# A change to a kernel

A Trainium2 kernel in raw Bass. Each change is traced through the code before it is run; then its result is given, and at the end why.

## The inputs

From the reference program:

~~~python
kernel_name = 'mk_early_fusion_d1_tok_img1024_r4_4797b3'
~~~

The reference program's inputs, by name, type and shape:

~~~text
x: float32 [16, 3, 96, 96]
txt: float32 [16, 128, 256]
L0_tok_W_lin: float32 [256, 768]
L0_tok_b_lin: float32 [256]
L0_tok_class_token: float32 [1, 1, 256]
L0_tok_position_embeddings: float32 [1, 37, 256]
L0_attn_Wq: float32 [256, 256]
L0_attn_Wk: float32 [256, 64]
L0_attn_Wv: float32 [256, 64]
L0_attn_Wo: float32 [256, 256]
L0_ffn_w1: float32 [1024, 256]
L0_ffn_conv_w: float32 [1024, 1, 3]
L0_ffn_conv_b: float32 [1024]
L0_ffn_w2: float32 [256, 1024]
~~~

## The kernel

This version passes the check below. Parts that the changes do not touch are left out, as marked.

~~~python
import numpy as np
from contextlib import ExitStack
import concourse.bass as bass
from concourse import mybir
F32 = mybir.dt.float32
BF16 = mybir.dt.bfloat16
F32R = mybir.dt.float32r
U16 = mybir.dt.uint16
ALU = mybir.AluOpType
ACT = mybir.ActivationFunctionType
AX = mybir.AxisListType
B = 16
CH, IMG, PATCH = 3, 96, 16
GRID = IMG // PATCH
NPATCH = GRID * GRID
TXT = 128
SEQ = 1 + NPATCH + TXT
D = 256
HQ, HKV, HD = 16, 4, 16
REP = HQ // HKV
HALF_WINDOW = 32
HID = 1024
LN_EPS = 1e-5
QMAX = 127.0
CLIP_MIN = 1e-5
PAIRS = B // 2
T = 2 * SEQ
NT = 3
TT = T // NT
KD = D // 128
MH = HID // 128
QB = 30
NB = T // QB
QP = REP * QB
KW = QB + 2 * HALF_WINDOW
SLOTS = 4
GROUPS = [range(g, min(g + SLOTS, NB)) for g in range(0, NB, SLOTS)]
VSTRIDE = 2 * HD
QK = HKV * HD
QGROUPS = REP + 1
KROWS = 2 * CH * PATCH
HALFP = PATCH // 2
NTOK = B * NPATCH
TOKT = -(-NTOK // 128)
LAST_TOK = NTOK - 128 * (TOKT - 1)
MAGIC = 12582912.0
NEG = -1e30
def key_start(j):
    return min(max(QB * j - HALF_WINDOW, 0), T - KW)
C_ID = 0
C_SEL = C_ID + 128
C_ROPE = C_SEL + HKV
C_KVM = C_ROPE + NT * 2 * HD
C_ONE = C_KVM + HKV
C_END = C_ONE + 128
STEP = 12
EMBED, NORM1 = 0, 1
TURN_XN, PROJECT_QK, ROPE = 2, 3, 3
TURN_Q = 9
PROJECT_V = (10, 12)
V_SPLIT = 8
SCORES = STEP
TURN_P, CONTEXT = SCORES + 1, SCORES + 2
CTX_END = [CONTEXT + js[-1] for js in GROUPS]
PICK = [t + 1 for t in CTX_END]
TURN_INV = [t + 1 for t in PICK]
PROJECT_OUT = TURN_INV[-1] + 1
NORM2 = PROJECT_OUT + 1
TURN_XQ = NORM2 + 3
UP = TURN_XQ + 1
TURN_Y, SILU = UP + 2, UP + 3
SCALES2 = SILU + MH
DOWN = SCALES2 + 1
class Counts:
    def __init__(self, eng, n, loads=1):
        self.eng, self.n, self.per_load, self.known, self.older = eng, n, 16 * loads, {}, None
    def value(self, factor, less=0):
        if isinstance(self.n, int):
            return self.n * factor - less
        if (factor, less) not in self.known:
            if less:
                self.known[factor, less] = self.eng.snap(self.value(factor) - less)
            else:
                self.known[factor, less] = self.eng.snap(self.n * factor if factor > 1 else self.n)
        return self.known[factor, less]
    @property
    def pair(self):
        return self.value(1)
    @property
    def dma(self):
        return self.value(16)
    @property
    def loads(self):
        return self.value(self.per_load)
    def block(self, j):
        return self.value(NB, NB - 1 - j)
    def tile(self, m):
        return self.value(MH, MH - 1 - m)
def in_flight(eng, pairs, loads=1):
    ages = [None if n is None else Counts(eng, n, loads) for n in pairs]
    for young, old in zip(ages, ages[1:]):
        if young is not None:
            young.older = old
    return ages
def due(ages, slot, start, count=1):
    times = [(n, slot + STEP * age - start) for age, n in enumerate(ages) if n is not None]
    return [(n, k) for n, k in times if 0 <= k < count]
def run_pairs(eng, step, loads=1):
    step(in_flight(eng, [1], loads))
    step(in_flight(eng, [2, 1], loads))
    step(in_flight(eng, [3, 2, 1], loads))
    with eng.Fori(1, PAIRS - 2) as i:
        step(in_flight(eng, [i + 3, i + 2, i + 1, i], loads))
    step(in_flight(eng, [None, PAIRS, PAIRS - 1, PAIRS - 2], loads))
    step(in_flight(eng, [None, None, PAIRS, PAIRS - 1], loads))
    step(in_flight(eng, [None, None, None, PAIRS], loads))
# ... lines 117 to 141 left out
def build(nc, x, txt, w_lin, b_lin, cls, pos, wq, wk, wv, wo, w1, conv_w, conv_b, w2, consts, maskbits, out):
    with ExitStack() as ctx:
        def sb(name, shape, dt=F32):
            return ctx.enter_context(nc.sbuf_tensor(name, shape, dt))
        def sem(name):
            return ctx.enter_context(nc.semaphore(name))
        def sems(name, n):
            return [sem(f"{name}{k}") for k in range(n)]
        tok_dram = nc.dram_tensor("tok_scratch", (NTOK, D), F32, kind="Internal").ap()
# ... lines 151 to 190 left out
        shared = sb("shared", [128, B * GRID * IMG + HALFP])
# ... lines 192 to 223 left out
        mv2 = sb("mv2", [TT, NT, 2])
        ve2 = sb("ve2", [TT, NT])
        rs2 = sb("rs2", [TT, NT])
        xn2 = sb("xn2", [TT, NT, D])
        am1 = sb("am1", [TT, 4, NT])
# ... lines 229 to 235 left out
        th, at = carve(shared, at, TT, [2, NT * 128])
        g, at = carve(shared, at, TT, [NT, HID])
        gr, at = carve(shared, at, TT, [HID])
        gq, at = carve(shared, at, TT, [NT, HID], BF16)
        osb, at = carve(shared, at, TT, [NT, D])
        am2 = sb("am2", [TT, 5, NT])
        gqT = sb("gqT", [128, 2, MH * TT], BF16)
        banks = [ctx.enter_context(nc.psum_tensor(f"bank{k}", [128, 512], F32)) for k in range(8)]
        S_BANK, PT_BANK, C_BANK, N_BANK, F_BANK, Z_BANK, YT_BANK, G_BANK = banks
        consts_in, maskbits_in, wts_in, wo_in, w12_in, wlin_in, img_in, cls_in, tok_out = (sem(s) for s in (
            "consts_in", "maskbits_in", "wts_in", "wo_in", "w12_in", "wlin_in", "img_in", "cls_in", "tok_out"))
        zeroed = sem("zeroed")
        identb_made = sem("identb_made")
        wl_turned, wl_kept = sem("wl_turned"), sem("wl_kept")
        tok_summed, tok_kept = sem("tok_summed"), sem("tok_kept")
        w_absed, w_sumall, w_scaled, w_ternary, w_turned, w_kept = (sem(s) for s in (
            "w_absed", "w_sumall", "w_scaled", "w_ternary", "w_turned", "w_kept"))
        setup_chain = sem("setup_chain")
        hin_loaded, embedded = sem("hin_loaded"), sem("embedded")
        h0_young_in, h0_in, h1_old_in = sem("h0_young_in"), sem("h0_in"), sem("h1_old_in")
        stats1, aggr1, var1, rstd1, xn_made = sem("stats1"), sem("aggr1"), sem("var1"), sem("rstd1"), sem("xn_made")
        xnT_turned, xnT_kept = sems("xnT_turned", KD), sems("xnT_kept", KD)
        qk_done, qk_kept, q_split = sems("qk_done", NT), sems("qk_kept", NT), sems("q_split", NT)
        rope_parts, roped, q_high = (sems(s, NT) for s in ("rope_parts", "roped", "q_high"))
        v_done, v_kept = sems("v_done", 2), sems("v_kept", 2)
        qT_turned, qT_kept = sems("qT_turned", 2 * NT), sems("qT_kept", 2 * NT)
        kT_turned, kbd_kept = sem("kT_turned"), sem("kbd_kept")
        scored, maxed, shifted, exped, p_turned, pT_kept = (sem(s) for s in (
            "scored", "maxed", "shifted", "exped", "p_turned", "pT_kept"))
        NG = len(GROUPS)
        ctx_done, ctx_kept = sems("ctx_done", NG), sems("ctx_kept", NG)
        sums_picked, sums_inv, inv_spread, inv_turned, ctx_normed = (sems(s, NG) for s in (
            "sums_picked", "sums_inv", "inv_spread", "inv_turned", "ctx_normed"))
        wo_done, h1_made = sems("wo_done", NT), sems("h1_made", NT)
        stats2, aggr2, var2, rstd2, xn2_made = sem("stats2"), sem("aggr2"), sem("var2"), sem("rstd2"), sem("xn2_made")
        max1, clip1, inv1, scale1, diag_made = sem("max1"), sem("clip1"), sem("inv1"), sem("scale1"), sem("diag_made")
        x_rounded, xq_made = sems("x_rounded", NT), sem("xq_made")
        xqT_turned, xqT_kept, sT_done, sT_kept = sem("xqT_turned"), sem("xqT_kept"), sem("sT_done"), sem("sT_kept")
        up_done, dequanted, mid_tap, left_tap, conv_done, y_turned, tanhed, silued = (sem(s) for s in (
            "up_done", "dequanted", "mid_tap", "left_tap", "conv_done", "y_turned", "tanhed", "silued"))
        max2, clip2, inv2, scale2 = sem("max2"), sem("clip2"), sem("inv2"), sem("scale2")
        g_rounded, gq_made = sems("g_rounded", NT), sems("gq_made", NT)
# ... lines 278 to 280 left out
        LOADS_PER_PAIR = 6
        WEIGHT_LOADS = KD * REP + 4
# ... lines 283 to 289 left out
        def wait_apart(eng, semaphore, value):
            eng.wait_ge(zeroed, 1)
            eng.wait_ge(semaphore, value)
        block = ctx.enter_context(nc.Block())
        @block.sync
        def _(sp):
# ... lines 296 to 315 left out
            sp.sem_inc(stored, 16)
            def load(i):
                parts = [
                    (hin[txt0:TT, 0, :], txt_v[i, 0, 0:n00, :]),
# ... lines 320 to 329 left out
            def step(ages, nxt):
                young, att, ffn, leaving = (ages + [None] * 3)[:4]
                if nxt is not None:
                    sp.wait_ge(embedded, young.pair)
                    load(nxt)
                if att is not None:
                    if ffn is not None:
                        sp.wait_ge(h1_made[NT - 1], ffn.pair)
                    sp.wait_ge(h0_young_in, att.dma)
                    sp.dma_start(h0[:, :, :], h0_young[:, :, :]).then_inc(h0_in, 16)
                if young is not None:
                    sp.wait_ge(embedded, young.pair)
                    if att is not None:
                        sp.wait_ge(h0_in, att.dma)
                    sp.dma_start(h0_young[:, :, :], emb[:, :, :]).then_inc(h0_young_in, 16)
                if ffn is not None:
                    sp.wait_ge(h1_made[NT - 1], ffn.pair)
                    if leaving is not None:
                        sp.wait_ge(ffn_added[NT - 1], leaving.pair)
                    sp.dma_start(h1_old[:, :, :], h1[:, :, :]).then_inc(h1_old_in, 16)
                if leaving is not None:
                    sp.wait_ge(ffn_added[NT - 1], leaving.pair)
                    sp.dma_start(out_v[leaving.pair - 1], osb[:, :, :]).then_inc(stored, 16)
# ... lines 353 to 360 left out
        def _(pool):
# ... lines 362 to 386 left out
            def embed(n):
                pool.wait_ge(hin_loaded, n.loads)
                if n.older is not None:
                    pool.wait_ge(h0_young_in, n.older.dma)
                nc.gpsimd.tensor_tensor(emb[:, :, :], hin[:, :, :], base[:, :, :], ALU.add).then_inc(embedded, 1)
            def rstd(n, var, ve, rs, done):
                pool.wait_ge(var, n.pair)
                nc.gpsimd.tensor_tensor(rs[:, :], ve[:, :], half_neg[:, :], ALU.pow).then_inc(done, 1)
            def rope(n, t):
                heads = HQ + HKV
                pool.wait_ge(qk_kept[t], n.pair)
                if t:
                    pool.wait_ge(q_split[t - 1], n.pair)
# ... lines 400 to 417 left out
            def quant_x(n):
                wait_apart(pool, scale1, n.pair)
                for t in range(NT):
                    nc.gpsimd.tensor_scalar(xr[:, t, :], xn2[:, t, :], am1[:, 2, t:t + 1], MAGIC,
                                            ALU.mult, ALU.add).then_inc(x_rounded[t], 1)
                for t in range(NT):
                    wait_apart(pool, x_rounded[t], n.pair)
                    o = nc.gpsimd.tensor_scalar(xq[:, t, :], xr[:, t, :], -MAGIC, 1.0, ALU.add, ALU.mult)
                o.then_inc(xq_made, 1)
            def quant_g(n, t):
                wait_apart(pool, scale2, n.pair)
                if t:
                    pool.wait_ge(gq_made[t - 1], n.pair)
                nc.gpsimd.tensor_scalar(gr, g[:, t, :], am2[:, 2, t:t + 1], MAGIC,
                                        ALU.mult, ALU.add).then_inc(g_rounded[t], 1)
                wait_apart(pool, g_rounded[t], n.pair)
                nc.gpsimd.tensor_scalar(gq[:, t, :], gr, -MAGIC, 1.0,
                                        ALU.add, ALU.mult).then_inc(gq_made[t], 1)
            def spread_inv(n, k):
                cnt = len(GROUPS[k])
                pool.wait_ge(sums_inv[k], n.pair)
                nc.gpsimd.tensor_tensor(
                    rx[:, k % 2, 0:cnt, :].rearrange("p j (k v) -> p (j k) v", k=HKV),
                    rcp[:, k % 2, 0:cnt * HKV].unsqueeze(2).to_broadcast([QP, cnt * HKV, VSTRIDE]),
                    ones[0:QP, 0:1].unsqueeze(2).to_broadcast([QP, cnt * HKV, VSTRIDE]),
                    ALU.mult).then_inc(inv_spread[k], 1)
            def step(ages):
                for s in range(STEP):
                    for n, _ in due(ages, s, EMBED):
                        embed(n)
                        rstd(n, var1, ve1, rs1, rstd1)
                    for n, _ in due(ages, s, NORM2 + 1):
                        rstd(n, var2, ve2, rs2, rstd2)
                    for n, _ in due(ages, s, NORM2 + 2):
                        quant_x(n)
                    for k in range(NG):
                        for n, _ in due(ages, s, PICK[k]):
                            spread_inv(n, k)
                    for n, t in due(ages, s, SCALES2, NT):
                        quant_g(n, t)
                    for n, t in due(ages, s, ROPE, NT):
                        rope(n, t)
            run_pairs(pool, step, LOADS_PER_PAIR)
        @block.scalar
        def _(act):
            for s in range(4):
# ... lines 464 to 467 left out
            for s in range(4):
                act.wait_ge(w_turned, s + 1)
                src = banks[4 + s][:, :].bitcast(BF16)
                if s < 2:
                    dst = w1T[:, s, :]
                else:
                    t = s - 2
                    dst = w2T[:, :, t * 128:(t + 1) * 128]
                    src = src.rearrange("p (m d) -> p m d", m=MH)
                nc.scalar.copy(dst, src).then_inc(w_kept, 1)
            act.wait_ge(wts_in, 16 * WEIGHT_LOADS)
            act.wait_ge(zeroed, 3)
            def keep_xnT(n, k):
                act.wait_ge(xnT_turned[k], n.pair)
                nc.scalar.copy(xnT[:, k, :], F_BANK[:, 0:T]).then_inc(xnT_kept[k], 1)
            def keep_qk(n, t):
                act.wait_ge(qk_done[t], n.pair)
                nc.scalar.copy(qk[:, t, :], F_BANK[0:TT, 0:QGROUPS * QK]).then_inc(qk_kept[t], 1)
            def keep_v(n, part):
                j0, j1 = ((0, V_SPLIT), (V_SPLIT, NB))[part]
                act.wait_ge(v_done[part], n.pair)
                nc.scalar.copy(vw[:, j0:j1, :, 0:HD],
                               F_BANK[0:KW, 0:(j1 - j0) * QK].rearrange("p (j k h) -> p j k h", k=HKV, h=HD)
                               ).then_inc(v_kept[part], 1)
            def keep_q(n, load):
                t, dst = load // 2, (q_hl, q_lh)[load % 2]
                act.wait_ge(qT_turned[load], n.pair)
                nc.scalar.copy(dst[:, t * TT:(t + 1) * TT, :].bitcast(F32R),
                               F_BANK[:, 0:REP * TT].rearrange("p (r c) -> p c r", r=REP)
                               ).then_inc(qT_kept[load], 1)
            def keep_k(n):
                act.wait_ge(kT_turned, n.pair)
                for kv in range(HKV):
                    o = nc.scalar.activation(kbd[:, kv, :].bitcast(F32R), F_BANK[:, 0:T], ACT.Copy,
                                             scale=kvmask[:, kv:kv + 1])
                o.then_inc(kbd_kept, 1)
            def keep_mid(n):
                act.wait_ge(sT_done, n.pair)
                nc.scalar.copy(sT[:, :], YT_BANK[:, 0:T]).then_inc(sT_kept, 1)
                act.wait_ge(xqT_turned, n.pair)
                nc.scalar.copy(xqT[:, :, :],
                               Z_BANK[:, :].bitcast(BF16)[:, 0:KD * T].rearrange("p (k c) -> p k c", k=KD)
                               ).then_inc(xqT_kept, 1)
            def mid(n, m):
                act.wait_ge(dequanted, n.tile(m))
                nc.scalar.activation(u[:, m % 4, :].rearrange("p (b s) -> p b s", b=2), hp[:, m % 4, :, 1:SEQ + 1],
                                     ACT.Identity, bias=cb[:, m:m + 1], scale=cw[:, m, 1:2]).then_inc(mid_tap, 1)
            def tanh(n, m):
                act.wait_ge(y_turned, n.tile(m))
                if m >= 2:
                    act.wait_ge(silued, n.tile(m - 2))
                nc.scalar.activation(th[:, m % 2, :], YT_BANK[0:TT, 0:NT * 128], ACT.Tanh,
                                     scale=0.5).then_inc(tanhed, 1)
            def exp(n, j):
                act.wait_ge(shifted, n.block(j))
                if j >= 3:
                    act.wait_ge(p_turned, n.block(j - 3))
                nc.scalar.activation(pr[:, j % 3, :], sm[:, j % 3, :], ACT.Exp,
                                     scale=HD ** -0.5).then_inc(exped, 1)
            def keep_pT(n, j):
                act.wait_ge(p_turned, n.block(j))
                nc.scalar.copy(pT[:, j % 3, :], PT_BANK[0:KW, 0:HKV * QP]).then_inc(pT_kept, 1)
            def keep_ctx(n, k):
                js = GROUPS[k]
                act.wait_ge(ctx_done[k], n.pair)
                nc.scalar.copy(ctxT[:, js[0] * QB:(js[-1] + 1) * QB, :],
                               C_BANK[:, 0:len(js) * QP].rearrange("p (q r) -> p q r", r=REP)).then_inc(ctx_kept[k], 1)
            def keep_gqT(n, t):
                act.wait_ge(gqT_turned[t], n.pair)
                if t == 2:
                    act.wait_ge(down_done[0], n.pair)
                nc.scalar.copy(gqT[:, t % 2, :], G_BANK[:, :].bitcast(BF16)[:, 0:MH * TT]).then_inc(gqT_kept[t], 1)
            def step(ages):
                for s in range(STEP):
                    for n, j in due(ages, s, SCORES + 1, NB):
                        exp(n, j)
                    for n, _ in due(ages, s, TURN_XN):
                        keep_xnT(n, 0)
                    for n, t in due(ages, s, PROJECT_QK, 2):
                        keep_qk(n, 0) if t == 0 else keep_qk(n, 2)
                    for n, t in due(ages, s, TURN_Q, NT):
                        keep_q(n, 2 * t)
                    for n, t in due(ages, s, DOWN, NT):
                        keep_gqT(n, t)
                    for n, m in due(ages, s, TURN_Y, MH):
                        tanh(n, m)
                    for n, t in due(ages, s, TURN_Q, NT):
                        keep_q(n, 2 * t + 1)
                    for n, _ in due(ages, s, TURN_XN):
                        keep_xnT(n, 1)
                    for n, _ in due(ages, s, PROJECT_QK):
                        keep_qk(n, 1)
                    for n, j in due(ages, s, TURN_P, NB):
                        keep_pT(n, j)
                    for n, _ in due(ages, s, TURN_Q + 2):
                        keep_k(n)
                    for part in range(2):
                        for n, _ in due(ages, s, PROJECT_V[part]):
                            keep_v(n, part)
                    for n, _ in due(ages, s, TURN_XQ):
                        keep_mid(n)
                    for n, m in due(ages, s, UP, MH):
                        mid(n, m)
                    for k in range(NG):
                        for n, _ in due(ages, s, CTX_END[k]):
                            keep_ctx(n, k)
            run_pairs(act, step)
        @block.vector
        def _(dve):
            link_count = [0]
            def link(o):
                link_count[0] += 1
                o.then_inc(setup_chain, 1)
                dve.wait_ge(setup_chain, link_count[0])
# ... lines 582 to 614 left out
            def norm1(n):
                dve.wait_ge(rstd1, n.pair)
                for t in range(NT):
                    o = nc.vector.tensor_scalar(xn[:, t, :], emb[:, t, :], mv1[:, t, 0:1], rs1[:, t:t + 1],
                                                ALU.subtract, ALU.mult)
                o.then_inc(xn_made, 1)
            def norm2(n):
                dve.wait_ge(rstd2, n.pair)
                for t in range(NT):
                    o = nc.vector.tensor_scalar(xn2[:, t, :], h1[:, t, :], mv2[:, t, 0:1], rs2[:, t:t + 1],
                                                ALU.subtract, ALU.mult)
                o.then_inc(xn2_made, 1)
                dve.wait_ge(xn2_made, n.pair)
                nc.vector.tensor_reduce(am1[:, 0, :], xn2[:, :, :], axis=AX.X, op=ALU.max,
                                        apply_absolute_value=True).then_inc(max1, 1)
                dve.wait_ge(max1, n.pair)
                nc.vector.tensor_scalar(am1[:, 1, :], am1[:, 0, :], CLIP_MIN, None, ALU.max).then_inc(clip1, 1)
                dve.wait_ge(clip1, n.pair)
                nc.vector.reciprocal(am1[:, 3, :], am1[:, 1, :]).then_inc(inv1, 1)
                dve.wait_ge(inv1, n.pair)
                nc.vector.tensor_scalar(am1[:, 2, :], am1[:, 3, :], QMAX, None, ALU.mult).then_inc(scale1, 1)
                for t in range(NT):
                    o = nc.vector.tensor_scalar(diag[:, t * TT:(t + 1) * TT], ident[0:TT, 0:TT], am1[:, 1, t:t + 1],
                                                w1s[0:TT, 0:1], ALU.mult, ALU.mult)
                o.then_inc(diag_made, 1)
            def dequant(n, m):
                dve.wait_ge(up_done, n.tile(m))
                if m == 0:
                    dve.wait_ge(sT_kept, n.pair)
                nc.vector.tensor_tensor(hp[:, m % 4, :, 1:SEQ + 1],
                                        Z_BANK[:, 0:T].rearrange("p (b s) -> p b s", b=2),
                                        sT[:, :].rearrange("p (b s) -> p b s", b=2), ALU.mult).then_inc(dequanted, 1)
            def tap(n, m, side, after, done):
                dve.wait_ge(after, n.tile(m))
                u_v = u[:, m % 4, :].rearrange("p (b s) -> p b s", b=2)
                nc.vector.scalar_tensor_tensor(out=u_v, in0=hp[:, m % 4, :, side:side + SEQ],
                                               scalar=cw[:, m, side:side + 1], in1=u_v,
                                               op0=ALU.mult, op1=ALU.add).then_inc(done, 1)
            def silu(n, m):
                dve.wait_ge(tanhed, n.tile(m))
                nc.vector.scalar_tensor_tensor(out=g[:, :, m * 128:(m + 1) * 128],
                                               in0=th[:, m % 2, :].rearrange("p (t c) -> p t c", t=NT), scalar=1.0,
                                               in1=YT_BANK[0:TT, 0:NT * 128].rearrange("p (t c) -> p t c", t=NT),
                                               op0=ALU.add, op1=ALU.mult).then_inc(silued, 1)
            def scales2(n):
                dve.wait_ge(silued, n.tile(MH - 1))
                nc.vector.tensor_reduce(am2[:, 0, :], g[:, :, :], axis=AX.X, op=ALU.max,
                                        apply_absolute_value=True).then_inc(max2, 1)
                dve.wait_ge(max2, n.pair)
                nc.vector.tensor_scalar(am2[:, 1, :], am2[:, 0, :], 2 * CLIP_MIN, None, ALU.max).then_inc(clip2, 1)
                dve.wait_ge(clip2, n.pair)
                nc.vector.reciprocal(am2[:, 3, :], am2[:, 1, :]).then_inc(inv2, 1)
                dve.wait_ge(inv2, n.pair)
                nc.vector.tensor_scalar(am2[:, 2, :], am2[:, 3, :], QMAX, None, ALU.mult).then_inc(scale2, 1)
                nc.vector.tensor_scalar(am2[:, 4, :], am2[:, 1, :], w2s[0:TT, 0:1], None, ALU.mult).then_inc(undo2, 1)
            def row_max(n, j):
                dve.wait_ge(scored, n.block(j))
                nc.vector.tensor_reduce(mx[:, j % 4, :],
                                        S_BANK[0:QP, 0:HKV * KW].rearrange("p (k c) -> p k c", k=HKV),
                                        axis=AX.X, op=ALU.max).then_inc(maxed, 1)
            def shift(n, j):
                dve.wait_ge(maxed, n.block(j))
                if j >= 3:
                    dve.wait_ge(exped, n.block(j - 3))
                nc.vector.tensor_tensor(sm[:, j % 3, :].rearrange("p (k c) -> p k c", k=HKV),
                                        S_BANK[0:QP, 0:HKV * KW].rearrange("p (k c) -> p k c", k=HKV),
                                        mx[:, j % 4, :].unsqueeze(2).to_broadcast([QP, HKV, KW]),
                                        ALU.subtract).then_inc(shifted, 1)
            def invert_sums(n, k):
                cnt = len(GROUPS[k]) * HKV
                dve.wait_ge(sums_picked[k], n.pair)
                nc.vector.reciprocal(rcp[:, k % 2, 0:cnt], N_BANK[0:QP, 0:cnt]).then_inc(sums_inv[k], 1)
            def norm_ctx(n, k):
                js = GROUPS[k]
                span = slice(js[0] * QB, (js[-1] + 1) * QB)
                dve.wait_ge(inv_turned[k], n.pair)
                nc.vector.tensor_tensor(ctxn[:, span, :], ctxT[:, span, :],
                                        N_BANK[:, 0:len(js) * QP].rearrange("p (c r) -> p c r", r=REP),
                                        ALU.mult).then_inc(ctx_normed[k], 1)
            def stats1_of(n):
                dve.wait_ge(embedded, n.pair)
                stats_of(n, emb, st1, mv1, ve1, stats1, aggr1, var1)
            def stats2_of(n):
                for t in range(NT):
                    dve.wait_ge(h1_made[t], n.pair)
                stats_of(n, h1, st2, mv2, ve2, stats2, aggr2, var2)
            def add_att(n, t):
                dve.wait_ge(wo_done[t], n.pair)
                if t == 0:
                    dve.wait_ge(h0_in, n.dma)
                    if n.older is not None:
                        dve.wait_ge(h1_old_in, n.older.dma)
                nc.vector.tensor_tensor(h1[:, t, :], N_BANK[0:TT, 0:D], h0[:, t, :],
                                        ALU.add).then_inc(h1_made[t], 1)
            def add_ffn(n, t):
                dve.wait_ge(down_done[t], n.pair)
                if t == 0:
                    dve.wait_ge(undo2, n.pair)
                    dve.wait_ge(h1_old_in, n.dma)
                    dve.wait_ge(stored, n.dma)
                o = nc.vector.scalar_tensor_tensor(out=osb[:, t, :], in0=G_BANK[0:TT, 0:D], scalar=am2[:, 4, t:t + 1],
                                                   in1=h1_old[:, t, :], op0=ALU.mult, op1=ALU.add)
                o.then_inc(ffn_added[t], 1)
            def step(ages):
                for s in range(STEP):
                    for n, m in due(ages, s, UP + 1, MH):
                        tap(n, m, 0, mid_tap, left_tap)
                    for n, j in due(ages, s, SCORES, NB):
                        row_max(n, j)
                    for n, m in due(ages, s, UP + 1, MH):
                        tap(n, m, 2, left_tap, conv_done)
                    for n, j in due(ages, s, SCORES, NB):
                        shift(n, j)
                    for n, _ in due(ages, s, EMBED):
                        stats1_of(n)
                    for n, _ in due(ages, s, NORM1):
                        norm1(n)
                    for n, m in due(ages, s, SILU, MH):
                        silu(n, m)
                    for n, t in due(ages, s, DOWN + 1, NT):
                        add_ffn(n, t)
                    for n, _ in due(ages, s, PROJECT_OUT):
                        add_att(n, 0)
                    for n, _ in due(ages, s, PROJECT_OUT + 1):
                        add_att(n, 1)
                        add_att(n, 2)
                    for n, m in due(ages, s, UP, MH):
                        dequant(n, m)
                    for n, _ in due(ages, s, NORM2):
                        stats2_of(n)
                    for n, _ in due(ages, s, NORM2 + 1):
                        norm2(n)
                    for n, _ in due(ages, s, SCALES2):
                        scales2(n)
                    for k in range(NG):
                        for n, _ in due(ages, s, PICK[k]):
                            invert_sums(n, k)
                        for n, _ in due(ages, s, TURN_INV[k]):
                            norm_ctx(n, k)
            run_pairs(dve, step)
        @block.tensor
        def _(pe):
            pe.wait_ge(consts_in, 16)
            pe.wait_ge(wlin_in, 16)
            for s in range(4):
                dt, px0 = s // 2, 4 * (s % 2)
                for n in range(4):
                    o = nc.tensor.transpose(banks[s][0:KROWS, n * 128:(n + 1) * 128], wlin[:, dt, px0 + n::HALFP], ident)
                o.then_inc(wl_turned, 1)
            pe.wait_ge(w_absed, 1)
            nc.tensor.matmul(banks[7][:, 0:2], ones, wabs[:, :], start=True, stop=True).then_inc(w_sumall, 1)
            pe.wait_ge(wl_kept, 4)
            pe.wait_ge(img_in, 16 * 2 * CH * GRID)
            for s in range(TOKT):
                rows = 128 if s < TOKT - 1 else LAST_TOK
                if s >= 4:
                    pe.wait_ge(tok_kept, s - 3)
# ... lines 772 to 778 left out
            for s in range(4):
                pe.wait_ge(w_ternary, 1 if s < 2 else 2)
                dst = banks[4 + s][:, :].bitcast(BF16)
                for m in range(MH):
# ... lines 783 to 790 left out
            pe.wait_ge(zeroed, 3)
            def turn_xn(n, k):
                if k == 0:
                    pe.wait_ge(xn_made, n.pair)
                    if n.older is not None:
                        pe.wait_ge(v_kept[1], n.older.pair)
                else:
                    pe.wait_ge(xnT_kept[k - 1], n.pair)
                for t in range(NT):
                    o = nc.tensor.transpose(F_BANK[:, t * TT:(t + 1) * TT],
                                            xn[:, t, k * 128:(k + 1) * 128], ident[0:TT, 0:TT])
                o.then_inc(xnT_turned[k], 1)
            def project_qk(n, t):
                pe.wait_ge(xnT_kept[KD - 1] if t == 0 else qk_kept[t - 1], n.pair)
                for k in range(KD):
                    o = nc.tensor.matmul(F_BANK[0:TT, 0:QGROUPS * QK], xnT[:, k, t * TT:(t + 1) * TT],
                                         wqk[:, k, :], start=(k == 0), stop=(k == KD - 1))
                o.then_inc(qk_done[t], 1)
            def project_v(n, part):
                j0, j1 = ((0, V_SPLIT), (V_SPLIT, NB))[part]
                pe.wait_ge(kbd_kept if part else qT_kept[3], n.pair)
                for j in range(j0, j1):
                    k0 = key_start(j)
                    for k in range(KD):
                        o = nc.tensor.matmul(F_BANK[0:KW, (j - j0) * QK:(j - j0 + 1) * QK],
                                             xnT[:, k, k0:k0 + KW], wv_sb[:, k, :],
                                             start=(k == 0), stop=(k == KD - 1))
                o.then_inc(v_done[part], 1)
            def turn_q(n, load):
                t, part = load // 2, load % 2
                if part == 0:
                    pe.wait_ge(q_split[t], n.pair)
                last_user = {0: qk_kept[NT - 1], 4: v_kept[0]}
                pe.wait_ge(last_user.get(load, qT_kept[load - 1]), n.pair)
                for r in range(REP):
                    o = nc.tensor.transpose(F_BANK[:, r * TT:(r + 1) * TT],
                                            qsp[:, t, r, part:part + 2, :].rearrange("p a c -> p (a c)"),
                                            ident[0:TT, 0:TT])
                o.then_inc(qT_turned[load], 1)
            def turn_k(n):
                pe.wait_ge(qT_kept[2 * NT - 1], n.pair)
                for t in range(NT):
                    o = nc.tensor.transpose(F_BANK[:, t * TT:(t + 1) * TT],
                                            qsp[:, t, REP, 0:2, :].rearrange("p a c -> p (a c)"), ident[0:TT, 0:TT])
                o.then_inc(kT_turned, 1)
            def spread_scale(n):
                pe.wait_ge(diag_made, n.pair)
                if n.older is not None:
                    pe.wait_ge(silued, n.older.tile(MH - 1))
                nc.tensor.matmul(YT_BANK[:, 0:T], ones[0:TT, :], diag[:, :], start=True, stop=True).then_inc(sT_done, 1)
            def turn_xq(n):
                pe.wait_ge(xq_made, n.pair)
                dst = Z_BANK[:, :].bitcast(BF16)
                for k in range(KD):
                    for t in range(NT):
                        o = nc.tensor.transpose(dst[:, k * T + t * TT:k * T + (t + 1) * TT],
                                                xq[:, t, k * 128:(k + 1) * 128], identb[0:TT, 0:TT])
                o.then_inc(xqT_turned, 1)
            def up(n, m):
                if m == 0:
                    pe.wait_ge(xqT_kept, n.pair)
                else:
                    pe.wait_ge(dequanted, n.tile(m - 1))
                for k in range(KD):
                    o = nc.tensor.matmul(Z_BANK[:, 0:T], w1T[:, k, m * 128:(m + 1) * 128], xqT[:, k, :],
                                         start=(k == 0), stop=(k == KD - 1))
                o.then_inc(up_done, 1)
            def turn_y(n, m):
                pe.wait_ge(conv_done, n.tile(m))
                if m == 0:
                    pe.wait_ge(sT_kept, n.pair)
                else:
                    pe.wait_ge(silued, n.tile(m - 1))
                for t in range(NT):
                    o = nc.tensor.transpose(YT_BANK[0:TT, t * 128:(t + 1) * 128],
                                            u[:, m % 4, t * TT:(t + 1) * TT], ident)
                o.then_inc(y_turned, 1)
            def scores(n, j):
                if j == 0:
                    pe.wait_ge(kbd_kept, n.pair)
                else:
                    pe.wait_ge(shifted, n.block(j - 1))
                k0 = key_start(j)
                dst = S_BANK[0:QP, 0:HKV * KW]
                nc.tensor.matmul(dst, identb[0:QP, 0:QP], mask_v[:, j, :].unsqueeze(1).to_broadcast([QP, HKV, KW]),
                                 start=True, stop=False)
                keys = kbd[:, :, k0:k0 + KW].bitcast(F32R)
                nc.tensor.matmul(dst, q_hl[:, j * QB:(j + 1) * QB, :].bitcast(F32R), keys, start=False, stop=False)
                nc.tensor.matmul(dst, q_lh[:, j * QB:(j + 1) * QB, :].bitcast(F32R), keys,
                                 start=False, stop=True).then_inc(scored, 1)
            def turn_p(n, j):
                pe.wait_ge(exped, n.block(j))
                if j:
                    pe.wait_ge(pT_kept, n.block(j - 1))
                for kv in range(HKV):
                    o = nc.tensor.transpose(PT_BANK[0:KW, kv * QP:(kv + 1) * QP],
                                            pr[:, j % 3, kv * KW:(kv + 1) * KW], ident[0:QP, 0:QP])
                o.then_inc(p_turned, 1)
            def context(n, j):
                k = j // SLOTS
                pe.wait_ge(pT_kept, n.block(j))
                if j == 0:
                    pe.wait_ge(v_kept[0], n.pair)
                    pe.wait_ge(v_kept[1], n.pair)
                if k and j % SLOTS == 0:
                    pe.wait_ge(ctx_kept[k - 1], n.pair)
                col = (j % SLOTS) * QP
                for kv in range(HKV):
                    o = nc.tensor.matmul(C_BANK[VSTRIDE * kv:VSTRIDE * (kv + 1), col:col + QP],
                                         vw[:, j, kv, :], pT[:, j % 3, kv * QP:(kv + 1) * QP],
                                         start=True, stop=True)
                if j == GROUPS[k][-1]:
                    o.then_inc(ctx_done[k], 1)
            def pick_row_sums(n, k):
                pe.wait_ge(ctx_kept[k], n.pair)
                if k:
                    pe.wait_ge(ctx_normed[k - 1], n.pair)
                elif n.older is not None:
                    pe.wait_ge(h1_made[NT - 1], n.older.pair)
                for c, j in enumerate(GROUPS[k]):
                    o = nc.tensor.matmul(N_BANK[0:QP, c * HKV:(c + 1) * HKV], ctxT[:, j * QB:(j + 1) * QB, :],
                                         pick_sums, start=True, stop=True)
                o.then_inc(sums_picked[k], 1)
            def turn_inv(n, k):
                pe.wait_ge(inv_spread[k], n.pair)
                for c in range(len(GROUPS[k])):
                    o = nc.tensor.transpose(N_BANK[:, c * QP:(c + 1) * QP], rx[:, k % 2, c, :], ident[0:QP, 0:QP])
                o.then_inc(inv_turned[k], 1)
            def project_out(n, t):
                pe.wait_ge(ctx_normed[NG - 1] if t == 0 else h1_made[t - 1], n.pair)
                for r in range(REP):
                    o = nc.tensor.matmul(N_BANK[0:TT, 0:D], ctxn[:, t * TT:(t + 1) * TT, r], wo_sb[:, r, :],
                                         start=(r == 0), stop=(r == REP - 1))
                o.then_inc(wo_done[t], 1)
            def turn_gq(n, t):
                pe.wait_ge(gq_made[t], n.pair)
                if t:
                    pe.wait_ge(ffn_added[t - 1], n.pair)
                dst = G_BANK[:, :].bitcast(BF16)
                for m in range(MH):
                    o = nc.tensor.transpose(dst[:, m * TT:(m + 1) * TT], gq[:, t, m * 128:(m + 1) * 128],
                                            identb[0:TT, 0:TT])
                o.then_inc(gqT_turned[t], 1)
            def down(n, t):
                pe.wait_ge(gqT_kept[t], n.pair)
                for m in range(MH):
                    o = nc.tensor.matmul(G_BANK[0:TT, 0:D], gqT[:, t % 2, m * TT:(m + 1) * TT], w2T[:, m, :],
                                         start=(m == 0), stop=(m == MH - 1))
                o.then_inc(down_done[t], 1)
            def step(ages):
                for s in range(STEP):
                    for n, j in due(ages, s, SCORES, NB):
                        scores(n, j)
                    for n, _ in due(ages, s, TURN_XN):
                        turn_xn(n, 0)
                    for n, t in due(ages, s, PROJECT_QK, 2):
                        project_qk(n, 0) if t == 0 else project_qk(n, 2)
                    for n, t in due(ages, s, TURN_Q, NT):
                        turn_q(n, 2 * t)
                    for n, t in due(ages, s, DOWN, NT):
                        turn_gq(n, t)
                    for n, m in due(ages, s, UP, MH):
                        up(n, m)
                    for n, m in due(ages, s, TURN_Y, MH):
                        turn_y(n, m)
                    for n, t in due(ages, s, TURN_Q, NT):
                        turn_q(n, 2 * t + 1)
                    for k in range(NG):
                        for n, _ in due(ages, s, TURN_INV[k]):
                            turn_inv(n, k)
                        for n, _ in due(ages, s, PICK[k]):
                            pick_row_sums(n, k)
                    for n, _ in due(ages, s, PROJECT_OUT):
                        project_out(n, 0)
                    for n, _ in due(ages, s, PROJECT_OUT + 1):
                        project_out(n, 1)
                    for n, _ in due(ages, s, TURN_XN):
                        turn_xn(n, 1)
                    for n, _ in due(ages, s, PROJECT_QK):
                        project_qk(n, 1)
                    for n, j in due(ages, s, TURN_P, NB):
                        turn_p(n, j)
                    for n, _ in due(ages, s, TURN_Q + 2):
                        turn_k(n)
                    for n, j in due(ages, s, CONTEXT, NB):
                        context(n, j)
                    for n, t in due(ages, s, DOWN, NT):
                        down(n, t)
                    for part in range(2):
                        for n, _ in due(ages, s, PROJECT_V[part]):
                            project_v(n, part)
                    for n, _ in due(ages, s, TURN_XQ):
                        spread_scale(n)
                        turn_xq(n)
                    for n, _ in due(ages, s, PROJECT_OUT + 1):
                        project_out(n, 2)
            run_pairs(pe, step)
_INS = ['x', 'txt', 'L0_tok_W_lin', 'L0_tok_b_lin', 'L0_tok_class_token', 'L0_tok_position_embeddings',
        'L0_attn_Wq', 'L0_attn_Wk', 'L0_attn_Wv', 'L0_attn_Wo', 'L0_ffn_w1', 'L0_ffn_conv_w', 'L0_ffn_conv_b',
        'L0_ffn_w2']
def kernel(**inputs):
    import numpy as _np
    import concourse.bacc as _bacc
    from concourse import mybir as _mybir
    from concourse.bass_utils import run_bass_kernel_spmd as _run
# ... lines 996 to 998 left out
    for name, a in [(n, inputs[n]) for n in _INS] + [("consts", table), ("masks", masks)]:
        a = _np.ascontiguousarray(a)
        arrays[f"in_{name}"] = a
        args.append(nc.dram_tensor(f"in_{name}", a.shape, _mybir.dt.from_np(a.dtype), kind="ExternalInput").ap())
    out = nc.dram_tensor("out", (B, SEQ, D), F32, kind="ExternalOutput").ap()
# ... lines 1004 to 1007 left out
~~~

## The check

Each version is built for the chip and then run in the instruction-level simulator with its race detector on. The run must end, and the outputs must be finite and agree with the reference within bounds. A version can fail by a data race, a semaphore race, a deadlock, NaN or inf, wrong values, a read of memory that it has not written, or a refusal by the build. The simulator fills memory that was never written with NaN and refuses most reads of bytes that still belong to an earlier tile. The race detector takes semaphore waits and drains, with what follows from them, as order. Queue order serves between TensorE's matmuls and transposes, except in the row-tile case below; on another engine it does not order a compute instruction's write after an earlier compute instruction's read, whatever the distance. It also counts as data races, when nothing orders them, two engines on one PSUM bank and 32-partition quadrant, reads included; two matmuls from different row tiles of one tiling mode into one bank and quadrant; and two Pool instructions in which different Q7 cores both read or both write the same 16 partitions, the cores being counted from each operand's start partition. A wait on an engine's compute instruction covers its earlier compute instructions. Most reads of SBUF or PSUM bytes last written under another tensor's name are refused, padding included.

## Change 1, to the kernel above

~~~diff
--- before.py
+++ after.py
@@ -56,17 +56,17 @@
 STEP = 12
 EMBED, NORM1 = 0, 1
 TURN_XN, PROJECT_QK, ROPE = 2, 3, 3
-TURN_Q = 9
-PROJECT_V = (10, 12)
+TURN_Q = (5, 6, 8, 9, 10, 10)
+PROJECT_V = (9, 11)
 V_SPLIT = 8
-SCORES = STEP
+SCORES = 11
 TURN_P, CONTEXT = SCORES + 1, SCORES + 2
 CTX_END = [CONTEXT + js[-1] for js in GROUPS]
 PICK = [t + 1 for t in CTX_END]
 TURN_INV = [t + 1 for t in PICK]
 PROJECT_OUT = TURN_INV[-1] + 1
-NORM2 = PROJECT_OUT + 1
-TURN_XQ = NORM2 + 3
+NORM2 = PROJECT_OUT + NT
+TURN_XQ = NORM2 + 2
 UP = TURN_XQ + 1
 TURN_Y, SILU = UP + 2, UP + 3
 SCALES2 = SILU + MH
@@ -242,6 +242,7 @@
         gqT = sb("gqT", [128, 2, MH * TT], BF16)
         banks = [ctx.enter_context(nc.psum_tensor(f"bank{k}", [128, 512], F32)) for k in range(8)]
         S_BANK, PT_BANK, C_BANK, N_BANK, F_BANK, Z_BANK, YT_BANK, G_BANK = banks
+        LAST_Q = 2 * NT - 1
         consts_in, maskbits_in, wts_in, wo_in, w12_in, wlin_in, img_in, cls_in, tok_out = (sem(s) for s in (
             "consts_in", "maskbits_in", "wts_in", "wo_in", "w12_in", "wlin_in", "img_in", "cls_in", "tok_out"))
         zeroed = sem("zeroed")
@@ -446,9 +447,9 @@
                     for n, _ in due(ages, s, EMBED):
                         embed(n)
                         rstd(n, var1, ve1, rs1, rstd1)
+                    for n, _ in due(ages, s, NORM2):
+                        rstd(n, var2, ve2, rs2, rstd2)
                     for n, _ in due(ages, s, NORM2 + 1):
-                        rstd(n, var2, ve2, rs2, rstd2)
-                    for n, _ in due(ages, s, NORM2 + 2):
                         quant_x(n)
                     for k in range(NG):
                         for n, _ in due(ages, s, PICK[k]):
@@ -493,7 +494,7 @@
                 t, dst = load // 2, (q_hl, q_lh)[load % 2]
                 act.wait_ge(qT_turned[load], n.pair)
                 nc.scalar.copy(dst[:, t * TT:(t + 1) * TT, :].bitcast(F32R),
-                               F_BANK[:, 0:REP * TT].rearrange("p (r c) -> p c r", r=REP)
+                               (S_BANK if load == LAST_Q else F_BANK)[:, 0:REP * TT].rearrange("p (r c) -> p c r", r=REP)
                                ).then_inc(qT_kept[load], 1)
             def keep_k(n):
                 act.wait_ge(kT_turned, n.pair)
@@ -541,33 +542,33 @@
                 for s in range(STEP):
                     for n, j in due(ages, s, SCORES + 1, NB):
                         exp(n, j)
+                    for n, m in due(ages, s, TURN_Y, MH):
+                        tanh(n, m)
                     for n, _ in due(ages, s, TURN_XN):
                         keep_xnT(n, 0)
                     for n, t in due(ages, s, PROJECT_QK, 2):
-                        keep_qk(n, 0) if t == 0 else keep_qk(n, 2)
-                    for n, t in due(ages, s, TURN_Q, NT):
-                        keep_q(n, 2 * t)
+                        keep_qk(n, 2 * t)
+                    for load in range(2 * NT - 1):
+                        for n, _ in due(ages, s, TURN_Q[load]):
+                            keep_q(n, load)
                     for n, t in due(ages, s, DOWN, NT):
                         keep_gqT(n, t)
-                    for n, m in due(ages, s, TURN_Y, MH):
-                        tanh(n, m)
-                    for n, t in due(ages, s, TURN_Q, NT):
-                        keep_q(n, 2 * t + 1)
+                    for n, m in due(ages, s, UP, MH):
+                        mid(n, m)
+                    for n, j in due(ages, s, TURN_P, NB):
+                        keep_pT(n, j)
                     for n, _ in due(ages, s, TURN_XN):
                         keep_xnT(n, 1)
                     for n, _ in due(ages, s, PROJECT_QK):
                         keep_qk(n, 1)
-                    for n, j in due(ages, s, TURN_P, NB):
-                        keep_pT(n, j)
-                    for n, _ in due(ages, s, TURN_Q + 2):
+                    for n, _ in due(ages, s, TURN_Q[-1]):
+                        keep_q(n, 2 * NT - 1)
                         keep_k(n)
                     for part in range(2):
                         for n, _ in due(ages, s, PROJECT_V[part]):
                             keep_v(n, part)
                     for n, _ in due(ages, s, TURN_XQ):
                         keep_mid(n)
-                    for n, m in due(ages, s, UP, MH):
-                        mid(n, m)
                     for k in range(NG):
                         for n, _ in due(ages, s, CTX_END[k]):
                             keep_ctx(n, k)
@@ -717,33 +718,30 @@
                 o.then_inc(ffn_added[t], 1)
             def step(ages):
                 for s in range(STEP):
-                    for n, m in due(ages, s, UP + 1, MH):
-                        tap(n, m, 0, mid_tap, left_tap)
+                    for n, m in due(ages, s, SILU, MH):
+                        silu(n, m)
                     for n, j in due(ages, s, SCORES, NB):
                         row_max(n, j)
-                    for n, m in due(ages, s, UP + 1, MH):
-                        tap(n, m, 2, left_tap, conv_done)
+                    for n, m in due(ages, s, UP, MH):
+                        dequant(n, m)
                     for n, j in due(ages, s, SCORES, NB):
                         shift(n, j)
                     for n, _ in due(ages, s, EMBED):
                         stats1_of(n)
                     for n, _ in due(ages, s, NORM1):
                         norm1(n)
-                    for n, m in due(ages, s, SILU, MH):
-                        silu(n, m)
+                    for n, _ in due(ages, s, NORM2):
+                        stats2_of(n)
+                    for n, m in due(ages, s, UP + 1, MH):
+                        tap(n, m, 0, mid_tap, left_tap)
+                    for n, m in due(ages, s, UP + 1, MH):
+                        tap(n, m, 2, left_tap, conv_done)
+                    for n, _ in due(ages, s, NORM2):
+                        norm2(n)
                     for n, t in due(ages, s, DOWN + 1, NT):
                         add_ffn(n, t)
-                    for n, _ in due(ages, s, PROJECT_OUT):
-                        add_att(n, 0)
-                    for n, _ in due(ages, s, PROJECT_OUT + 1):
-                        add_att(n, 1)
-                        add_att(n, 2)
-                    for n, m in due(ages, s, UP, MH):
-                        dequant(n, m)
-                    for n, _ in due(ages, s, NORM2):
-                        stats2_of(n)
-                    for n, _ in due(ages, s, NORM2 + 1):
-                        norm2(n)
+                    for n, t in due(ages, s, PROJECT_OUT, NT):
+                        add_att(n, t)
                     for n, _ in due(ages, s, SCALES2):
                         scales2(n)
                     for k in range(NG):
@@ -820,15 +818,19 @@
                 t, part = load // 2, load % 2
                 if part == 0:
                     pe.wait_ge(q_split[t], n.pair)
-                last_user = {0: qk_kept[NT - 1], 4: v_kept[0]}
-                pe.wait_ge(last_user.get(load, qT_kept[load - 1]), n.pair)
+                if load == LAST_Q:
+                    if n.older is not None:
+                        pe.wait_ge(shifted, n.older.block(NB - 1))
+                else:
+                    last_user = {0: qk_kept[NT - 1], 4: v_kept[0]}
+                    pe.wait_ge(last_user.get(load, qT_kept[load - 1]), n.pair)
                 for r in range(REP):
-                    o = nc.tensor.transpose(F_BANK[:, r * TT:(r + 1) * TT],
+                    o = nc.tensor.transpose((S_BANK if load == LAST_Q else F_BANK)[:, r * TT:(r + 1) * TT],
                                             qsp[:, t, r, part:part + 2, :].rearrange("p a c -> p (a c)"),
                                             ident[0:TT, 0:TT])
                 o.then_inc(qT_turned[load], 1)
             def turn_k(n):
-                pe.wait_ge(qT_kept[2 * NT - 1], n.pair)
+                pe.wait_ge(qT_kept[LAST_Q - 1], n.pair)
                 for t in range(NT):
                     o = nc.tensor.transpose(F_BANK[:, t * TT:(t + 1) * TT],
                                             qsp[:, t, REP, 0:2, :].rearrange("p a c -> p (a c)"), ident[0:TT, 0:TT])
@@ -941,39 +943,36 @@
                 for s in range(STEP):
                     for n, j in due(ages, s, SCORES, NB):
                         scores(n, j)
-                    for n, _ in due(ages, s, TURN_XN):
-                        turn_xn(n, 0)
-                    for n, t in due(ages, s, PROJECT_QK, 2):
-                        project_qk(n, 0) if t == 0 else project_qk(n, 2)
-                    for n, t in due(ages, s, TURN_Q, NT):
-                        turn_q(n, 2 * t)
-                    for n, t in due(ages, s, DOWN, NT):
-                        turn_gq(n, t)
                     for n, m in due(ages, s, UP, MH):
                         up(n, m)
                     for n, m in due(ages, s, TURN_Y, MH):
                         turn_y(n, m)
-                    for n, t in due(ages, s, TURN_Q, NT):
-                        turn_q(n, 2 * t + 1)
+                    for n, _ in due(ages, s, TURN_XN):
+                        turn_xn(n, 0)
+                    for n, t in due(ages, s, PROJECT_QK, 2):
+                        project_qk(n, 2 * t)
+                    for load in range(2 * NT):
+                        for n, _ in due(ages, s, TURN_Q[load]):
+                            turn_q(n, load)
+                    for n, t in due(ages, s, DOWN, NT):
+                        turn_gq(n, t)
                     for k in range(NG):
                         for n, _ in due(ages, s, TURN_INV[k]):
                             turn_inv(n, k)
                         for n, _ in due(ages, s, PICK[k]):
                             pick_row_sums(n, k)
-                    for n, _ in due(ages, s, PROJECT_OUT):
-                        project_out(n, 0)
-                    for n, _ in due(ages, s, PROJECT_OUT + 1):
-                        project_out(n, 1)
+                    for n, t in due(ages, s, PROJECT_OUT, NT):
+                        project_out(n, t)
+                    for n, j in due(ages, s, TURN_P, NB):
+                        turn_p(n, j)
+                    for n, j in due(ages, s, CONTEXT, NB):
+                        context(n, j)
                     for n, _ in due(ages, s, TURN_XN):
                         turn_xn(n, 1)
                     for n, _ in due(ages, s, PROJECT_QK):
                         project_qk(n, 1)
-                    for n, j in due(ages, s, TURN_P, NB):
-                        turn_p(n, j)
-                    for n, _ in due(ages, s, TURN_Q + 2):
+                    for n, _ in due(ages, s, TURN_Q[-1]):
                         turn_k(n)
-                    for n, j in due(ages, s, CONTEXT, NB):
-                        context(n, j)
                     for n, t in due(ages, s, DOWN, NT):
                         down(n, t)
                     for part in range(2):
@@ -982,8 +981,6 @@
                     for n, _ in due(ages, s, TURN_XQ):
                         spread_scale(n)
                         turn_xq(n)
-                    for n, _ in due(ages, s, PROJECT_OUT + 1):
-                        project_out(n, 2)
             run_pairs(pe, step)
 _INS = ['x', 'txt', 'L0_tok_W_lin', 'L0_tok_b_lin', 'L0_tok_class_token', 'L0_tok_position_embeddings',
         'L0_attn_Wq', 'L0_attn_Wk', 'L0_attn_Wv', 'L0_attn_Wo', 'L0_ffn_w1', 'L0_ffn_conv_w', 'L0_ffn_conv_b',
~~~

### Trace

**Step 1. Inventory of the diff.**
1. Constants: `TURN_Q` becomes a tuple of six slots, `PROJECT_V = (9, 11)`, `SCORES = 11`, `NORM2 = PROJECT_OUT + NT`, `TURN_XQ = NORM2 + 2`.
2. `LAST_Q = 5` is added in `build`.
3. Pool: `rstd` for norm2 moves to slot `NORM2`, `quant_x` to `NORM2 + 1`.
4. `keep_q` reads S_BANK for load 5.
5. ACT order: `tanh` early, `mid` and `keep_pT` after `keep_gqT`, load 5 just before `keep_k`.
6. DVE order: `silu` first, then `row_max`, `dequant`, `shift`; taps adjacent; `add_att` one per slot.
7. `turn_q(5)` writes S_BANK and waits `shifted` of the older pair; `turn_k` waits `qT_kept[4]`.
8. PE order: `up`, `turn_y` move ahead of `turn_xn`, `turn_q`, `turn_gq`; `turn_p`, `context` move up; `project_out` one per slot.

**Step 2. Slot numbers.** SEQ = 165, T = 330, TT = 110, NB = 11, groups 4, 4, 3. SCORES 11, TURN_P 12, CONTEXT 13, CTX_END 16/20/23, PICK 17/21/24, TURN_INV 18/22/25, PROJECT_OUT 26, NORM2 29, TURN_XQ 31, UP 32, TURN_Y 34, SILU 35, SCALES2 43, DOWN 44. The last `add_ffn` is at 45 + 2 = 47, which is slot 11 of age 3. Everything fits four ages.

**Step 3. S_BANK for load 5.** Could older scores still be read? The last older `shift(n, 10)` is at slot 21, the young pair's slot 9; `turn_q(5)` at slot 10 waits `shifted` for `n.older.block(10)`, which covers `row_max` also. Width is 4 x 110 = 440 of 512 fp32. `scores(n, 0)` at slot 11 waits `kbd_kept`, and ACT issues `keep_k` after `keep_q(5)`, so that read is covered. For pair 1 the setup reads of the token banks precede the data that reaches `embed` through tok_scratch. This use is ordered.

**Step 4. F_BANK chain.** Young slots: xn 2, qk 3/3/4, q loads 5, 6, 8, 9, `project_v(0)` 9 (waits `qT_kept[3]`), load 4 at 10 (waits `v_kept[0]`), `turn_k` 10 (waits `qT_kept[4]`), `project_v(1)` 11 (waits `kbd_kept`). The next pair's `turn_xn` waits `v_kept[1]`. Each user waits for the previous reader.

**Step 5. q_hl, q_lh, kbd, vw overwrites.** Older `scores(j)` runs at young slot j - 1. Load 0 at slot 5 writes tokens 0 to 109, last read by j = 3 at slot 2. Load 2 at slot 8 writes 110 to 219, last read by j = 7 at slot 6. Load 4 at slot 10 follows j = 10 at slot 9. `keep_q` waits `qT_turned`, a later PE instruction. Older `context(7)` is at slot 8, before `project_v(0)` at 9; `context(10)` precedes `project_v(1)` within slot 11. Covered.

**Step 6. N_BANK, h1 and the norm.** `project_out` and `add_att` run at 26, 27, 28, chained by `h1_made[t - 1]`. The next pair's `pick_row_sums(0)` at 17 (older slot 29) waits older `h1_made[2]`. In slot 29 DVE issues `stats2_of`, Pool answers with `rstd` on `var2`, then `norm2` waits `rstd2`; no cycle. `quant_x` at 30 waits `scale1`, before `turn_xq` at 31.

**Step 7. FFN loop and deadlock.** `turn_y(m)` at 34+m needs `conv_done(m)` from slot 33+m and `silued(m-1)` from the same slot, where `silu` stands first and needs `tanhed(m-1)` from the slot before. `dequant(m)` needs `up_done(m)` of its own slot; `up(m)` needs `dequanted(m-1)`. `mid(m)` feeds `tap` one slot later. No cycle appears. For hp and u with four buffers, `up(m)` follows `turn_y(m-3)` on PE, which waited `conv_done(m-3)`; reuse of m - 4 is covered.

**Step 8. g across pairs.** `quant_g(older, t)` on Pool reads `g[:, t, :]` at slots 43, 44, 45, step slots 7, 8, 9 of age 3. `silu(n, 0)` of the age 2 pair writes `g[:, :, 0:128]` at slot 35, step slot 11. Which wait puts `quant_g(older, 2)` before it? `silu` waits only `tanhed`. `tanh(n, 0)` waits `y_turned`. `turn_y(n, 0)` waits `conv_done` and `sT_kept`. The only PE wait on `gq_made[2]` is in `turn_gq(older, 2)`, slot 46 = step slot 10, the same slot as `turn_y(n, 0)`. In the old order `turn_gq` came before `turn_y`, so `y_turned` carried it. Now `turn_y` comes first and does not. On ACT, `tanh` likewise now precedes `keep_gqT`.

**Step 9. Other paths, with an age 1 pair.** In the steady step PE issues `turn_inv(k=1)` at slot 22 = step slot 10, after `turn_gq(older, 2)`. DVE's `norm_ctx(k=1)` in step slot 10 waits `inv_turned[1]`, so DVE then knows of `gq_made[2]` before `silu` in slot 11. In the Fori body and in the step with ages `[None, 8, 7, 6]` the pair is therefore ordered, by this unrelated attention work.

**Step 10. The step `[None, None, PAIRS, PAIRS - 1]`.** Here n = 8 is age 2, older = 7 is age 3, and no age 1 pair exists, so `turn_inv(k=1)` and `norm_ctx(k=1)` are not issued. The DVE waits before `silu(8, 0)`:
- slot 10: `dequant(8, 2)` waits `up_done`, and `up` precedes `turn_y` and `turn_gq(7, 2)`;
- slot 10: `tap(8, 1)` waits `mid_tap` for tile 1, an ACT instruction of slot 9;
- slot 10: `add_ffn(7, 1)` waits `down_done[1]`, issued by PE in slot 9, before `turn_gq(7, 2)`;
- slot 11: `silu(8, 0)` is first, ahead of `tap(8, 2)` and `add_ffn(7, 2)`, which would have carried `gq_made[2]`.

PE's earlier `turn_gq(7, 1)` waited `gq_made[1]`, but `quant_g(7, 2)` reads g only after `gq_made[1]`, so that does not cover its read. No DVE wait in slots 9 to 11 names a Pool semaphore. The write of `g[:, 2, 0:128]` by DVE and the read of `g[:, 2, :]` by Pool are unordered. The Trainium skill's big-picture page says engines run in parallel unless a semaphore lies between them.

**Step 11. Remaining overwrites.** th and YT_BANK of the older pair are covered by `spread_scale`'s wait on older `silued`. pr and sm are covered through `keep_pT` and `kbd_kept` on ACT. C_BANK for the next pair is covered by `pT_kept` of block 0, after `keep_ctx` in slot 11. The left-out parts of `rope` and `carve` are not needed for step 10.

**Step 12. Weighing.** No build refusal, cycle or early fault was found. The forecast is a data race on g in the second-last drain step, between `silu(8, 0)` and `quant_g(7, 2)`. It comes from moving `turn_y` and `tanh` ahead of the gq work and `silu` to the front. Timing may well leave the values right, but the detector goes by waits.

Verdict before the run: it fails with a data race (chance of passing: 8 in 100).

### Result

The version failed with a data race.

~~~text
RaceCondition: Single-core race (core 0)
WRITE(shared) without proper synchronization with prior op READ(shared) which is Pool instruction #333, but this WRITE is only synchronized with Pool instructions through #332.
Prior Instruction I-594 :  PL TensorScalarPtr wait:S[gq_made1]>=7 out=[dt.float32@shared_set+5160:[[9224, 110], [1, 1024]]] in=[dt.float32@shared_set+4136:[[9224, 110], [1, 1024]], dt.float32@am2_set+8:[[15, 110], [1, 1]], 12582912] op0=AluOpType.mult reverse0=False op1=AluOpType.add reverse1=False apply_transpose=False is_tensor_scalar_addr=False is_scalar_tensor_tensor=False is_tensor_tensor_scan=False negate_second_output=False  update:S[g_rounded2]++1
Current Instruction I-2076 : DVE TensorScalarPtr wait:S[tanhed]>=57 out=[dt.float32@shared_set+2088:[[9224, 110], [1024, 3], [1, 128]]] in=[dt.float32@shared_set+1320:[[9224, 110], [1, 384]], 1, dt.float32@bank6_set:[[512, 110], [1, 384]]] op0=AluOpType.add reverse0=False op1=AluOpType.mult reverse1=False apply_transpose=False is_tensor_scalar_addr=False is_scalar_tensor_tensor=True is_tensor_tensor_scan=False negate_second_output=False  update:S[silued]++1
~~~

## Trying a fix

Step 10 found it. The prior line's `gq_made1>=7` and read offset 4136 = 2088 + 2 x 1024 are `quant_g(7, 2)`; the current line's `tanhed>=57` is `silu(8, 0)`. Before tile 0, DVE needs the older pair's `gq_made[NT - 1]`, which covers Pool instruction #333.

~~~diff
--- before.py
+++ after.py
@@ -653,4 +653,6 @@
                                                op0=ALU.mult, op1=ALU.add).then_inc(done, 1)
             def silu(n, m):
+                if m == 0 and n.older is not None:
+                    dve.wait_ge(gq_made[NT - 1], n.older.pair)
                 dve.wait_ge(tanhed, n.tile(m))
                 nc.vector.scalar_tensor_tensor(out=g[:, :, m * 128:(m + 1) * 128],
~~~

Tile 0 always falls in age 2, where `older` is the age 3 pair, so the wait orders every older read of g before the first write. Pool issues that `quant_g` two slots earlier, in step slot 9, and it needs only DVE work already issued, so no cycle arises. The next `gq_made[2]` increment follows `scales2`, after this wait. The left-out rope waits and a fault hidden in the last drain step are what remains. Chance of passing: 90 in 100.

The patched version passed the check.

The run confirms that the wait closes the race and that no cycle follows; it was not run on a chip. The patch cures the fault and keeps the new issue order. It orders slightly more than needed: `g_rounded[NT - 1]` marks the last read of g, while `gq_made[NT - 1]` also holds tile 0 back for the write of `gq`. "where `older` is the age 3 pair" fails for pair 1, whose `older` is None; the guard skips it.

## Why change 1 failed

A write needs a chain of waits from another engine's earlier read; the check's rule and the message say so. Before the change, PE issued `turn_gq` ahead of `turn_y`, so `y_turned` and then `tanhed` carried Pool's read to `silu`, which has no wait of its own on Pool. On a chip the engines run in parallel unless a semaphore lies between them, so Pool, if it lagged, could quantise overwritten values; that was not run.

The trace in hindsight. The forecast was right, by the right cause. Step 10 decided it, with the step that has no age 1 pair and the reason why `gq_made[1]` is not enough. Steps 8 and 9 supplied the lost order and the accidental one. Recounted: `quant_g(older, 2)` falls at 45, step slot 9; `turn_gq` at 46 and `turn_y` at 34, both step slot 10; `silu` at 35, step slot 11; all hold. The result fits step 9, since the reported pair is 8 against 7 rather than an earlier one. The patched version, which adds only the wait, settles for the check the doubts closed in steps 3 to 7 and 11. Step 3's sentence on the setup reads of the token banks rests on left-out lines; step 10 does not.

To carry over. When per-slot calls are reordered in a software pipeline, list each cross-engine buffer reuse whose writer has no wait of its own on the last reader, and retrace the chain in the drain steps too, where the work of a younger pair that supplied the order is absent.
